# A change to a kernel

A Trainium2 kernel in Tile for eight cores. Each change is traced through the code before it is run; then its result is given, and at the end why.

## The inputs

From the reference program:

~~~python
kernel_name = 'mk_adj_resnorm_d2_adj_r2_677684'
~~~

The reference program's inputs, by name, type and shape, before any split over the cores:

~~~text
x: bfloat16 [4096, 128]
adj: bfloat16 [4096, 4096]
L0_gnn_W1: bfloat16 [128, 128]
L0_gnn_b1: bfloat16 [128]
L0_gnn_W2: bfloat16 [128, 128]
L0_gnn_b2: bfloat16 [128]
L1_gnn_ff0_w: bfloat16 [2, 128, 128]
L1_gnn_ff1_w: bfloat16 [2, 128, 128]
L1_gnn_attn_w: bfloat16 [2, 256]
L1_gnn_g1: bfloat16 [128]
L1_gnn_b1: bfloat16 [128]
L1_gnn_g2: bfloat16 [128]
L1_gnn_b2: bfloat16 [128]
~~~

## The kernel

This version passes the check below. Lines that stand in the diff are not repeated here, as marked.

~~~python
from concourse import mybir
# ... lines 2 to 7 stand in the diff
EPS = 1e-5
BOUND = 30.0
G8 = [list(range(8))]
def input_shard_spec():
    rows = (("core_a", "core_b", "hbm"), None)
# ... lines 13 to 294 stand in the diff
~~~

## The check

Each version is built for the chip and then run in the instruction-level simulator with its race detector on. The run must end, and the outputs must be finite and agree with the reference within bounds. A version can fail by a data race, a semaphore race, a deadlock, NaN or inf, wrong values, a read of memory that it has not written, or a refusal by the build. The simulator fills memory that was never written with NaN and refuses most reads of bytes that still belong to an earlier tile. Tile gives a tile its slot at its first write; tiles of one tag take their slots in the order in which the code first writes them, while other ready work may be reordered; a deadlock over slots is found when the kernel is built.

## Change 1, to the kernel above

~~~diff
--- before.py
+++ after.py
@@ -2,6 +2,7 @@
 import concourse.bass as bass
 from concourse.masks import make_identity
 BF = mybir.dt.bfloat16
+F16 = mybir.dt.float16
 F32 = mybir.dt.float32
 ALU = mybir.AluOpType
 ACTF = mybir.ActivationFunctionType
@@ -13,282 +14,459 @@
     return {"adj": rows, "x": rows}
 def kernel(tc, ins, outs):
     nc = tc.nc
-    out = outs[0]
+    with tc.sbuf_pool(name="sb", bufs=1) as sb, tc.psum_pool(name="ps", bufs=1) as ps:
+        with tc.manual_schedule():
+            body(tc, nc, ins, outs[0], sb, ps)
+def body(tc, nc, ins, out, sb, ps):
     V, S, T, P = nc.vector, nc.scalar, nc.tensor, nc.gpsimd
-    with tc.sbuf_pool(name="sb", bufs=1) as sb, tc.psum_pool(name="ps", bufs=1) as ps:
-        ident = sb.tile([128, 128], BF, name="ident")
-        make_identity(nc, ident[:])
-        identf = sb.tile([128, 128], F32, name="identf")
-        V.tensor_copy(identf[:], ident[:])
-        onesf = sb.tile([128, 128], F32, name="onesf")
-        V.memset(onesf[:], 1.0)
-        one1 = sb.tile([1, 128], BF, name="one1")
-        V.memset(one1[:], 1.0)
-        ceps = sb.tile([128, 1], F32, name="ceps")
-        V.memset(ceps[:], EPS)
-        ceps2 = sb.tile([128, 1], F32, name="ceps2")
-        V.memset(ceps2[:], EPS * EPS)
-        adjv = ins["adj"][:, :].rearrange("(p t) j -> t p j", t=4)
-        A = [sb.tile([128, 4096], BF, tag="big", bufs=4, name=f"A{t}") for t in range(4)]
-        for t in range(4):
-            for q in range(2):
-                nc.sync.dma_start(out=A[t][:, q * 2048:(q + 1) * 2048], in_=adjv[t][:, q * 2048:(q + 1) * 2048])
-        xs = sb.tile([128, 4, 128], BF, name="xs")
-        S.dma_start(out=xs[:], in_=ins["x"][:, :].rearrange("(p t) f -> p t f", t=4))
-        def load(name, src, shape):
-            tl = sb.tile(shape, BF, name=name)
-            S.dma_start(out=tl[:], in_=src)
-            return tl
-        W1 = load("W1", ins["L0_gnn_W1"][:, :], [128, 128])
-        W2 = load("W2", ins["L0_gnn_W2"][:, :], [128, 128])
-        ff0 = load("ff0", ins["L1_gnn_ff0_w"][:, :, :].rearrange("k c f -> c k f"), [128, 2, 128])
-        ff1 = load("ff1", ins["L1_gnn_ff1_w"][:, :, :].rearrange("k c f -> c k f"), [128, 2, 128])
-        cols = sb.tile([128, 9], BF, name="cols")
-        with nc.allow_non_contiguous_dma("small parameter columns"):
-            S.dma_start(out=cols[:, 0:4], in_=ins["L1_gnn_attn_w"][:, :].rearrange("k (s c) -> c (k s)", s=2))
-            for k, nm in enumerate(["L1_gnn_g1", "L1_gnn_b1", "L1_gnn_g2", "L1_gnn_b2", "L0_gnn_b1"]):
-                S.dma_start(out=cols[:, 4 + k:5 + k], in_=ins[nm][:].unsqueeze(1))
-        b2row = load("b2row", ins["L0_gnn_b2"][:].unsqueeze(0), [1, 128])
-        colf = sb.tile([128, 9], F32, name="colf")
-        V.tensor_copy(colf[:], cols[:])
-        g1c, b1c, g2c, b2c, bgc = (colf[:, 4 + k:5 + k] for k in range(5))
-        onesb = sb.tile([128, 128], BF, name="onesb")
-        V.memset(onesb[:], 1.0)
-        b1bc = sb.tile([128, 128], BF, name="b1bc")
-        V.tensor_scalar(b1bc[:], onesb[:], b1c, None, op0=ALU.mult)
-        b2bc = sb.tile([128, 128], BF, name="b2bc")
-        V.tensor_scalar(b2bc[:], onesb[:], b2c, None, op0=ALU.mult)
-        ff1g, ff1T, Wx, VsB = [], [], [], []
-        vd = sb.tile([128, 2], BF, name="vd")
-        kst = sb.tile([128, 4], F32, name="kst")
-        v0 = ps.tile([128, 4], F32, tag="sm", bufs=2, name="v0")
-        for h in range(2):
-            for s_ in range(2):
-                T.matmul(v0[:, 2 * h + s_:2 * h + s_ + 1], lhsT=ff0[:, h, :], rhs=cols[:, 2 * h + s_:2 * h + s_ + 1], start=True, stop=True, skip_group_check=True)
-        v0b = sb.tile([128, 4], BF, name="v0b")
-        V.tensor_copy(v0b[:], v0[:])
-        vg = sb.tile([128, 4], F32, name="vg")
-        V.tensor_scalar(vg[:], v0[:], g1c, None, op0=ALU.mult)
-        V.tensor_copy(vd[:], vg[:].rearrange("p (h s) -> p h s", s=2)[:, :, 1])
-        kps = ps.tile([128, 4], F32, tag="sm", bufs=2, name="kps")
-        T.matmul(kps[:], lhsT=b1bc[:], rhs=v0b[:], start=True, stop=True)
-        V.tensor_copy(kst[:], kps[:])
-        for h in range(2):
-            vb = sb.tile([128, 128], BF, name=f"VsB{h}")
-            V.tensor_scalar(vb[:], onesb[:], vg[:, 2 * h:2 * h + 1], None, op0=ALU.mult)
-            VsB.append(vb)
-            tp = ps.tile([128, 128], BF, tag="sm", bufs=2, name=f"ff0p{h}")
-            T.transpose(tp[:], ff0[:, h, :], ident[:])
-            f0T = sb.tile([128, 128], BF, name=f"f0T{h}")
-            V.tensor_copy(f0T[:], tp[:])
-            f0g = sb.tile([128, 128], F32, name=f"f0g{h}")
-            V.tensor_scalar(f0g[:], tp[:], g1c, None, op0=ALU.mult)
-            sel = sb.tile([128, 128], F32, name=f"sel{h}")
-            V.tensor_scalar(sel[:], onesf[:], identf[:, 127:128], None, op0=ALU.mult)
-            r127 = ps.tile([128, 128], F32, tag="sm", bufs=2, name=f"r127{h}")
-            T.matmul(r127[:], lhsT=sel[:], rhs=f0g[:], start=True, stop=True)
-            wf = sb.tile([128, 128], F32, name=f"wf{h}")
-            V.tensor_tensor(wf[:], f0g[:], r127[:], op=ALU.subtract)
-            bps = ps.tile([128, 128], F32, tag="sm", bufs=2, name=f"bps{h}")
-            T.matmul(bps[:], lhsT=b1bc[:], rhs=f0T[:], start=True, stop=True)
-            wx = sb.tile([128, 129], BF, name=f"wx{h}")
-            V.scalar_tensor_tensor(wx[:, 0:128], bps[:], identf[:, 127:128], wf[:], op0=ALU.mult, op1=ALU.add)
-            V.tensor_copy(wx[:, 128:129], identf[:, 127:128])
-            Wx.append(wx)
-            tp1 = ps.tile([128, 128], BF, tag="sm", bufs=2, name=f"ff1p{h}")
-            T.transpose(tp1[:], ff1[:, h, :], ident[:])
-            f1T = sb.tile([128, 128], BF, name=f"f1T{h}")
-            V.tensor_copy(f1T[:], tp1[:])
-            ff1T.append(f1T)
-            f1g = sb.tile([128, 128], BF, name=f"f1g{h}")
-            V.tensor_scalar(f1g[:], tp1[:], g2c, None, op0=ALU.mult)
-            ff1g.append(f1g)
-        b2p = ps.tile([128, 128], F32, tag="sm", bufs=2, name="b2p")
-        T.matmul(b2p[:], lhsT=one1[:], rhs=b2row[:], start=True, stop=True)
-        xb = sb.tile([128, 4, 128], F32, name="xb")
-        for t in range(4):
-            V.tensor_tensor(xb[:, t, :], xs[:, t, :], b2p[:], op=ALU.add)
-        AT = sb.tile([128, 32, 512], BF, name="AT")
-        rs = sb.tile([128, 4, 2], F32, name="rs")
-        junk = sb.tile([128, 2048], BF, name="junk")
-        dcol = sb.tile([128, 4], F32, name="dcol")
-        DRB = sb.tile([128, 512], F32, name="DRB")
-        xo = sb.tile([128, 4, 128], BF, name="xo")
-        X1 = [sb.tile([128, 8, 128], BF, name=f"X1_{t}") for t in range(4)]
-        X2 = [sb.tile([128, 8, 128], BF, name=f"X2_{t}") for t in range(4)]
-        X3 = [sb.tile([128, 8, 66], F32, name=f"X3_{t}") for t in range(4)]
-        Y = sb.tile([128, 8, 512], BF, name="Y")
-        ev = 0
+    SYNC = mybir.DependencyInfo(mybir.DependencyClass.Sync, mybir.DependencyReason.DATA)
+    def after(inst, dep):
+        tc.add_manual_dep(inst.ins, dep.ins.name, SYNC)
+    def psm(shape, name, dt=F32):
+        return ps.tile(shape, dt, tag="sm", bufs=2, name=name)
+    def ptp(shape, name, dt=F32):
+        return ps.tile(shape, dt, tag="tp", bufs=4, name=name)
+    xs = sb.tile([128, 4, 128], BF, name="xs")
+    S.dma_start(out=xs[:], in_=ins["x"][:, :].rearrange("(p t) f -> p t f", t=4))
+    adjv = ins["adj"][:, :].rearrange("(p t) j -> t p j", t=4)
+    A = [sb.tile([128, 4096], BF, tag="big", bufs=4, name=f"A{t}") for t in range(4)]
+    loads = {}
+    for t in range(4):
+        for q in range(2):
+            loads[t, q] = nc.sync.dma_start(out=A[t][:, q * 2048:(q + 1) * 2048], in_=adjv[t][:, q * 2048:(q + 1) * 2048])
+    def load(name, src, shape):
+        tl = sb.tile(shape, BF, name=name)
+        nc.sync.dma_start(out=tl[:], in_=src)
+        return tl
+    W1 = load("W1", ins["L0_gnn_W1"][:, :], [128, 128])
+    W2 = load("W2", ins["L0_gnn_W2"][:, :], [128, 128])
+    prow = sb.tile([9, 128], BF, name="prow")
+    nc.sync.dma_start(out=prow[0:1, :], in_=ins["L0_gnn_b1"][:].unsqueeze(0))
+    nc.sync.dma_start(out=prow[1:5, :], in_=ins["L1_gnn_attn_w"][:, :].rearrange("k (s c) -> (k s) c", s=2))
+    for k, nm in enumerate(["L1_gnn_g1", "L1_gnn_b1", "L1_gnn_g2", "L1_gnn_b2"]):
+        nc.sync.dma_start(out=prow[5 + k:6 + k, :], in_=ins[nm][:].unsqueeze(0))
+    ff0 = load("ff0", ins["L1_gnn_ff0_w"][:, :, :].rearrange("k c f -> c k f"), [128, 2, 128])
+    ff1 = load("ff1", ins["L1_gnn_ff1_w"][:, :, :].rearrange("k c f -> c k f"), [128, 2, 128])
+    b2b = load("b2b", ins["L0_gnn_b2"][:].unsqueeze(0).broadcast_to([128, 128]), [128, 128])
+    ident = sb.tile([128, 128], BF, name="ident")
+    make_identity(nc, ident[:])
+    S.preload_act_table_set("natural_log_exp_and_others")
+    identf = sb.tile([128, 128], F32, name="identf")
+    V.tensor_copy(identf[:], ident[:])
+    onesf = sb.tile([128, 128], F32, name="onesf")
+    V.memset(onesf[:], 1.0)
+    onesb = sb.tile([128, 128], BF, name="onesb")
+    V.memset(onesb[:], 1.0)
+    ceps = sb.tile([128, 4], F32, name="ceps")
+    V.memset(ceps[:, 0:1], EPS)
+    V.memset(ceps[:, 1:2], EPS * EPS)
+    V.memset(ceps[:, 2:3], 4 * EPS)
+    pid = V.partition_id()
+    nident = sb.tile([128, 128], F16, name="nident")
+    V.tensor_scalar(nident[:], ident[:], -1.0, 1.0, op0=ALU.mult, op1=ALU.add)
+    base = sb.tile([128, 128], F32, name="base")
+    V.tensor_scalar(base[:], identf[:], identf[:, 127:128], None, op0=ALU.subtract)
+    AT = sb.tile([128, 32, 512], BF, name="AT")
+    rs = sb.tile([128, 4, 2], F32, name="rs")
+    junk = sb.tile([128, 2048], BF, name="junk")
+    dcol = sb.tile([128, 4], F32, name="dcol")
+    xo = sb.tile([128, 4, 128], BF, name="xo")
+    X1 = [sb.tile([128, 8, 128], BF, name=f"X1_{t}") for t in range(4)]
+    X2 = [sb.tile([128, 8, 128], BF, name=f"X2_{t}") for t in range(4)]
+    X3 = [sb.tile([128, 8, 66], F32, name=f"X3_{t}") for t in range(4)]
+    Y = sb.tile([128, 8, 512], BF, name="Y")
+    def gather(cc, k, dst, src):
+        inc = cc.remote_dma_broadcast_einops(dst, src, remote_sem=cc.sems[k], repeat="R p f -> S p R f")
+        cc.wait_inc(cc.sems[k], inc, acquire=[dst])
+        return cc.last_trigger
+    zT = ps.tile([128, 512], F32, tag="agg", bufs=2, name="zT")
+    DRB = ps.tile([128, 512], F32, tag="agg", bufs=2, name="DRB")
+    DRS = sb.tile([128, 512], F32, name="DRS")
+    def own(k):
+        T.matmul(zT[:, k * 128:(k + 1) * 128], lhsT=xo[:, k, :], rhs=ident[:], start=(k == 0), stop=False, skip_group_check=True)
+    def gcn1(t, i0, i1):
+        for r in range(8):
+            T.matmul(zT[:, i0 * 128:i1 * 128], lhsT=X1[t][:, r, :], rhs=AT[:, t * 8 + r, i0 * 128:i1 * 128], start=False, stop=False, skip_group_check=True)
+    def drb(t):
+        T.matmul(DRB[:, t * 128:(t + 1) * 128], lhsT=onesf[:], rhs=dgs[t][:], start=True, stop=True, skip_group_check=True)
+        S.copy(DRS[:, t * 128:(t + 1) * 128], DRB[:, t * 128:(t + 1) * 128])
+    dgs = []
+    with tc.collective(replica_groups=G8, shared_outs=[x_[:] for x_ in X1], sems=4) as cc:
         for t in range(4):
             Av = A[t][:].rearrange("p (r q s) -> p s r q", r=8, s=4)
-            for q in range(2):
-                V.tensor_scalar(junk[:], A[t][:, q * 2048:(q + 1) * 2048], 1.0, 0.0, op0=ALU.mult, op1=ALU.add, accum_out=rs[:, t, q:q + 1])
-                for sp in range(2):
-                    tp = ps.tile([128, 2, 4, 128], BF, tag="tp", bufs=4, name="tp")
-                    for s_ in range(2):
-                        for r in range(4):
-                            T.transpose(tp[:, s_, r, :], Av[:, sp * 2 + s_, q * 4 + r, :], ident[:])
-                    dst = AT[:].rearrange("p (s r) i -> p s r i", r=8)[:, sp * 2:sp * 2 + 2, q * 4:q * 4 + 4, t * 128:(t + 1) * 128]
-                    if ev % 2 == 0:
-                        V.tensor_copy(dst, tp[:])
-                    else:
-                        S.copy(dst, tp[:])
-                    ev += 1
+            tps = {}
+            def trans(q, sp):
+                tp = ptp([128, 2, 4, 128], "tp", BF)
+                for s_ in range(2):
+                    for r in range(4):
+                        T.transpose(tp[:, s_, r, :], Av[:, sp * 2 + s_, q * 4 + r, :], ident[:])
+                dst = AT[:].rearrange("p (s r) i -> p s r i", r=8)[:, sp * 2:sp * 2 + 2, q * 4:q * 4 + 4, t * 128:(t + 1) * 128]
+                tps[q, sp] = (dst, tp[:])
             deg = sb.tile([128, 1], F32, name=f"deg{t}")
+            dm = sb.tile([128, 1], F32, name=f"dm{t}")
+            gm = sb.tile([128, 1], F32, name=f"gm{t}")
+            trans(0, 0)
+            trans(0, 1)
+            V.tensor_scalar(junk[:], A[t][:, 0:2048], 1.0, 0.0, op0=ALU.mult, op1=ALU.add, accum_out=rs[:, t, 0:1])
+            S.copy(*tps[0, 1])
+            if t == 3:
+                gcn1(1, 0, 3)
+            trans(1, 0)
+            S.copy(*tps[1, 0])
+            trans(1, 1)
+            V.tensor_scalar(junk[:], A[t][:, 2048:4096], 1.0, 0.0, op0=ALU.mult, op1=ALU.add, accum_out=rs[:, t, 1:2])
             V.scalar_tensor_tensor(deg[:], rs[:, t, 0:1], 1.0, rs[:, t, 1:2], op0=ALU.add, op1=ALU.add)
-            dm = sb.tile([128, 1], F32, name=f"dm{t}")
             V.tensor_scalar(dm[:], deg[:], 1e-18, None, op0=ALU.max)
-            gm = sb.tile([128, 1], F32, name=f"gm{t}")
-            V.tensor_scalar(gm[:], deg[:], 0.0, None, op0=ALU.is_gt)
             S.activation(dm[:], dm[:], ACTF.Ln)
             S.activation(dm[:], dm[:], ACTF.Exp, scale=-0.5)
+            S.copy(*tps[1, 1])
+            V.tensor_scalar(gm[:], deg[:], 0.0, None, op0=ALU.is_gt)
+            V.tensor_copy(*tps[0, 0])
             V.tensor_tensor(dcol[:, t:t + 1], dm[:], gm[:], op=ALU.mult)
             V.tensor_scalar(xo[:, t, :], xs[:, t, :], dcol[:, t:t + 1], None, op0=ALU.mult)
-        def gather(cc, k, dst, src):
-            inc = cc.remote_dma_broadcast_einops(dst, src, remote_sem=cc.sems[k], repeat="R p f -> S p R f")
-            cc.wait_inc(cc.sems[k], inc, acquire=[dst])
-        with tc.collective(replica_groups=G8, shared_outs=[x_[:] for x_ in X1], sems=4) as cc:
-            for t in range(4):
-                gather(cc, t, X1[t][:], xo[:, t, :])
-        for t in range(4):
+            trig = gather(cc, t, X1[t][:], xo[:, t, :])
             dg = sb.tile([128, 128], F32, name=f"dg{t}")
-            V.tensor_scalar(dg[:], identf[:], dcol[:, t:t + 1], None, op0=ALU.mult)
-            dp = ps.tile([128, 128], F32, tag="sm", bufs=2, name="dp")
-            T.matmul(dp[:], lhsT=onesf[:], rhs=dg[:], start=True, stop=True)
-            S.copy(DRB[:, t * 128:(t + 1) * 128], dp[:])
-        zT = ps.tile([128, 512], F32, tag="agg", bufs=2, name="zT")
-        for t in range(4):
-            T.matmul(zT[:, t * 128:(t + 1) * 128], lhsT=xo[:, t, :], rhs=ident[:], start=(t == 0), stop=False, skip_group_check=True)
-        for t in range(4):
-            for r in range(8):
-                T.matmul(zT[:], lhsT=X1[t][:, r, :], rhs=AT[:, t * 8 + r, :], start=False, stop=(t == 3 and r == 7), skip_group_check=True)
-        zs = sb.tile([128, 512], BF, name="zs")
-        V.tensor_tensor(zs[:], zT[:], DRB[:], op=ALU.mult)
-        hp = ps.tile([128, 512], F32, tag="sm", bufs=2, name="hp")
-        T.matmul(hp[:], lhsT=W1[:], rhs=zs[:], start=True, stop=True)
-        h1 = sb.tile([128, 512], BF, name="h1")
-        S.activation(h1[:], hp[:], ACTF.Relu, bias=bgc)
-        y2 = sb.tile([128, 4, 128], BF, name="y2")
-        for t in range(4):
-            yp = ps.tile([128, 128], F32, tag="sm", bufs=2, name="yp")
-            T.matmul(yp[:], lhsT=h1[:, t * 128:(t + 1) * 128], rhs=W2[:], start=True, stop=True)
-            V.tensor_scalar(y2[:, t, :], yp[:], dcol[:, t:t + 1], None, op0=ALU.mult)
-        with tc.collective(replica_groups=G8, shared_outs=[x_[:] for x_ in X2], sems=4) as cc:
-            for t in range(4):
-                gather(cc, t, X2[t][:], y2[:, t, :])
-        MK = [sb.tile([128, 8, 512], BF, tag="big", bufs=4, name=f"MK{t}") for t in range(4)]
-        pid = V.partition_id()
-        for t in range(4):
-            for k in range(2):
-                V.tensor_scalar(MK[t][:, k * 4:(k + 1) * 4, :], AT[:, t * 8 + k * 4:t * 8 + (k + 1) * 4, :], 0.0, None, op0=ALU.is_gt)
-            sl = MK[t][:, bass.ds(pid, 1), t * 128:(t + 1) * 128]
+            P.tensor_scalar(dg[:], identf[:], dcol[:, t:t + 1], None, op0=ALU.mult)
+            dgs.append(dg)
+            if t == 0:
+                after(loads[2, 1], trig)
+            if t == 1:
+                after(loads[3, 1], trig)
+            if t == 2:
+                for k in range(2):
+                    drb(k)
+                own(0)
+                own(1)
+                gcn1(0, 0, 3)
+    MK = {}
+    def masks(t):
+        add = t % 2 == 0
+        MK[t] = sb.tile([128, 8, 512], F16 if add else BF, tag="big", bufs=4, name=f"MK{t}")
+        for k in range(2):
+            src = AT[:, t * 8 + k * 4:t * 8 + (k + 1) * 4, :]
+            if add:
+                V.tensor_scalar(MK[t][:, k * 4:(k + 1) * 4, :], src, 0.0, -60000.0, op0=ALU.is_le, op1=ALU.mult)
+            else:
+                V.tensor_scalar(MK[t][:, k * 4:(k + 1) * 4, :], src, 0.0, None, op0=ALU.is_gt)
+        sl = MK[t][:, bass.ds(pid, 1), t * 128:(t + 1) * 128]
+        if add:
+            V.tensor_tensor(sl, sl, nident[:].unsqueeze(1), op=ALU.mult)
+        else:
             V.tensor_tensor(sl, sl, ident[:].unsqueeze(1), op=ALU.max)
-        o2 = [ps.tile([128, 128], F32, tag="tp", bufs=4, name=f"o2_{t}") for t in range(4)]
+    ctp = psm([128, 16], "ctp", BF)
+    T.transpose(ctp[:, 0:9], prow[:], ident[0:9, 0:9])
+    colf = sb.tile([128, 9], F32, name="colf")
+    S.copy(colf[:], ctp[:, 0:9])
+    cols = sb.tile([128, 4], BF, name="cols")
+    S.copy(cols[:], ctp[:, 1:5])
+    bgc = colf[:, 0:1]
+    g1c, b1c, g2c, b2c = (colf[:, 5 + k:6 + k] for k in range(4))
+    gcn1(2, 0, 3)
+    own(2)
+    for k in range(3):
+        gcn1(k, 3, 4)
+    own(3)
+    drb(2)
+    drb(3)
+    masks(0)
+    masks(1)
+    L = sb.tile([128, 128], BF, name="L")
+    P.tensor_scalar(L[:], base[:], g1c, None, op0=ALU.mult)
+    P.tensor_copy(L[:, 127:128], b1c)
+    b2bc = sb.tile([128, 128], BF, name="b2bc")
+    P.tensor_scalar(b2bc[:], onesb[:], b2c, None, op0=ALU.mult)
+    b1bc = sb.tile([128, 128], BF, name="b1bc")
+    P.tensor_scalar(b1bc[:], onesb[:], b1c, None, op0=ALU.mult)
+    y2 = sb.tile([128, 4, 128], BF, name="y2")
+    zs = [sb.tile([128, 128], BF, name=f"zs{i}") for i in range(4)]
+    h1 = [sb.tile([128, 128], BF, name=f"h1{i}") for i in range(4)]
+    yps = {}
+    def bl(i):
+        return slice(i * 128, (i + 1) * 128)
+    def g1m(i):
+        for r in range(8):
+            T.matmul(zT[:, bl(i)], lhsT=X1[3][:, r, :], rhs=AT[:, 24 + r, bl(i)], start=False, stop=(r == 7), skip_group_check=True)
+        V.tensor_tensor(zs[i][:], zT[:, bl(i)], DRS[:, bl(i)], op=ALU.mult)
+    def g1w1(i):
+        hp = psm([128, 128], "hp")
+        T.matmul(hp[:], lhsT=W1[:], rhs=zs[i][:], start=True, stop=True)
+        S.activation(h1[i][:], hp[:], ACTF.Relu, bias=bgc)
+    def g1w2(i):
+        yp = psm([128, 128], "yp")
+        T.matmul(yp[:], lhsT=h1[i][:], rhs=W2[:], start=True, stop=True)
+        V.tensor_scalar(y2[:, i, :], yp[:], dcol[:, i:i + 1], None, op0=ALU.mult)
+        gather(cc, i, X2[i][:], y2[:, i, :])
+    with tc.collective(replica_groups=G8, shared_outs=[x_[:] for x_ in X2], sems=4) as cc:
+        g1m(0)
+        g1m(1)
+        g1w1(0)
+        g1m(2)
+        g1w2(0)
+        g1w1(1)
+        g1m(3)
+        g1w2(1)
+        g1w1(2)
+        g1w2(2)
+        g1w1(3)
+        g1w2(3)
+    xb = sb.tile([128, 4, 128], F32, name="xb")
+    P.tensor_tensor(xb[:], xs[:], b2b[:].unsqueeze(1).broadcast_to([128, 4, 128]), op=ALU.add)
+    v0 = psm([128, 4], "v0")
+    for h in range(2):
+        for s_ in range(2):
+            T.matmul(v0[:, 2 * h + s_:2 * h + s_ + 1], lhsT=ff0[:, h, :], rhs=cols[:, 2 * h + s_:2 * h + s_ + 1], start=True, stop=True, skip_group_check=True)
+    v0b = sb.tile([128, 4], BF, name="v0b")
+    V.tensor_copy(v0b[:], v0[:])
+    vg = sb.tile([128, 4], F32, name="vg")
+    V.tensor_scalar(vg[:], v0[:], g1c, None, op0=ALU.mult)
+    vd = sb.tile([128, 2], BF, name="vd")
+    V.tensor_copy(vd[:], vg[:].rearrange("p (h s) -> p h s", s=2)[:, :, 1])
+    kps = psm([128, 4], "kps")
+    T.matmul(kps[:], lhsT=b1bc[:], rhs=v0b[:], start=True, stop=True)
+    kst = sb.tile([128, 4], F32, name="kst")
+    VsB = []
+    for h in range(2):
+        vb = sb.tile([128, 128], BF, name=f"VsB{h}")
+        V.tensor_scalar(vb[:], onesb[:], vg[:, 2 * h:2 * h + 1], None, op0=ALU.mult)
+        VsB.append(vb)
+    V.tensor_copy(kst[:], kps[:])
+    masks(2)
+    masks(3)
+    f0T, f1T, ff1g, Wx = [], [], [], []
+    for h in range(2):
+        tp = psm([128, 128], f"ff0p{h}", BF)
+        T.transpose(tp[:], ff0[:, h, :], ident[:])
+        f = sb.tile([128, 128], BF, name=f"f0T{h}")
+        S.copy(f[:], tp[:])
+        f0T.append(f)
+        tp1 = psm([128, 128], f"ff1p{h}", BF)
+        T.transpose(tp1[:], ff1[:, h, :], ident[:])
+        f = sb.tile([128, 128], BF, name=f"f1T{h}")
+        S.copy(f[:], tp1[:])
+        f1T.append(f)
+        f = sb.tile([128, 128], BF, name=f"f1g{h}")
+        S.activation(f[:], tp1[:], ACTF.Copy, scale=g2c)
+        ff1g.append(f)
+    for h in range(2):
+        wp = psm([128, 128], f"wp{h}")
+        T.matmul(wp[:], lhsT=L[:], rhs=f0T[h][:], start=True, stop=True)
+        wx = sb.tile([128, 129], BF, name=f"wx{h}")
+        S.copy(wx[:, 0:128], wp[:])
+        P.tensor_copy(wx[:, 128:129], ident[:, 127:128])
+        Wx.append(wx)
+    def stats(src, name):
+        st = sb.tile([128, V.BN_STATS_DIM], F32, name="st_" + name)
+        V.bn_stats(st[:], src)
+        mv = sb.tile([128, V.BN_AGGR_DIM], F32, name="mv_" + name)
+        V.bn_aggr(mv[:], st[:])
+        return mv
+    def rstd(mv, name, bias, scale=1.0):
+        ra = sb.tile([128, 1], F32, name=name)
+        S.activation(ra[:], mv[:, 1:2], ACTF.Ln, scale=scale, bias=bias)
+        S.activation(ra[:], ra[:], ACTF.Exp, scale=-0.5)
+        return ra
+    o2 = [ptp([128, 128], f"o2_{t}") for t in range(4)]
+    x1 = sb.tile([128, 4, 128], F32, name="x1")
+    xe = sb.tile([128, 4, 66], F32, name="xe")
+    xeb = xe[:].bitcast(BF)
+    xhT = sb.tile([128, 512], BF, name="xhT")
+    v_, mv_, rb_ = {}, {}, {}
+    def g2(t, i):
+        for r in range(8):
+            T.matmul(o2[i][:], lhsT=AT[:, t * 8 + r, bl(i)], rhs=X2[t][:, r, :], start=False, stop=(t == 3 and r == 7))
+    def ln_a(i):
+        v_[i] = sb.tile([128, 128], F32, name=f"v{i}")
+        V.scalar_tensor_tensor(v_[i][:], o2[i][:], dcol[:, i:i + 1], xb[:, i, :], op0=ALU.mult, op1=ALU.add)
+        mv_[i] = stats(v_[i][:], f"l1{i}")
+        ra = rstd(mv_[i], f"ra{i}", ceps[:, 1:2], 1.0 + EPS)
+        V.tensor_scalar(xeb[:, i, 0:128], v_[i][:], mv_[i][:, 0:1], ra[:], op0=ALU.subtract, op1=ALU.mult)
+    def ln_b(i):
+        tp = psm([128, 128], "xtp", BF)
+        T.transpose(tp[:], xeb[:, i, 0:128], ident[:])
+        S.copy(xhT[:, bl(i)], tp[:])
+        P.memset(xeb[:, i, 127:128], 1.0)
+    def ln_c(i):
+        tps = psm([128, 2], "tps")
+        T.matmul(tps[:], lhsT=xhT[:, bl(i)], rhs=vd[:], start=True, stop=True)
+        V.tensor_tensor(xe[:, i, 64:66], tps[:], kst[:].rearrange("p (h s) -> p h s", s=2)[:, :, 1], op=ALU.add)
+        gather(cc, i, X3[i][:], xe[:, i, :])
+    for i in range(4):
+        T.matmul(o2[i][:], lhsT=ident[:], rhs=y2[:, i, :], start=True, stop=False)
+    for i in range(4):
+        g2(0, i)
+    with tc.collective(replica_groups=G8, shared_outs=[x_[:] for x_ in X3], sems=4) as cc:
         for i in range(4):
-            T.matmul(o2[i][:], lhsT=ident[:], rhs=y2[:, i, :], start=True, stop=False)
-        for t in range(4):
-            for i in range(4):
-                for r in range(8):
-                    T.matmul(o2[i][:], lhsT=AT[:, t * 8 + r, i * 128:(i + 1) * 128], rhs=X2[t][:, r, :], start=False, stop=(t == 3 and r == 7))
-        x1 = sb.tile([128, 4, 128], F32, name="x1")
-        xh = sb.tile([128, 4, 128], BF, name="xh")
-        xe = sb.tile([128, 4, 66], F32, name="xe")
-        xeb = xe[:].bitcast(BF)
-        xhT = sb.tile([128, 512], BF, name="xhT")
-        def stats(src, name):
-            st = sb.tile([128, V.BN_STATS_DIM], F32, name="st_" + name)
-            V.bn_stats(st[:], src)
-            mv = sb.tile([128, V.BN_AGGR_DIM], F32, name="mv_" + name)
-            V.bn_aggr(mv[:], st[:])
-            return mv
-        for i in range(4):
-            v = sb.tile([128, 128], F32, name=f"v{i}")
-            V.scalar_tensor_tensor(v[:], o2[i][:], dcol[:, i:i + 1], xb[:, i, :], op0=ALU.mult, op1=ALU.add)
-            mv = stats(v[:], f"l1{i}")
-            ra = sb.tile([128, 1], F32, name=f"ra{i}")
-            S.activation(ra[:], mv[:, 1:2], ACTF.Ln, scale=1.0 + EPS, bias=ceps2[:])
-            S.activation(ra[:], ra[:], ACTF.Exp, scale=-0.5)
-            rb = sb.tile([128, 1], F32, name=f"rb{i}")
-            S.activation(rb[:], mv[:, 1:2], ACTF.Ln, bias=ceps[:])
-            S.activation(rb[:], rb[:], ACTF.Exp, scale=-0.5)
-            V.tensor_scalar(xh[:, i, :], v[:], mv[:, 0:1], ra[:], op0=ALU.subtract, op1=ALU.mult)
-            V.tensor_scalar(x1[:, i, :], v[:], mv[:, 0:1], rb[:], op0=ALU.subtract, op1=ALU.mult)
-            V.tensor_copy(xeb[:, i, 0:127], xh[:, i, 0:127])
-            V.memset(xeb[:, i, 127:128], 1.0)
-            tp = ps.tile([128, 128], BF, tag="sm", bufs=2, name="xtp")
-            T.transpose(tp[:], xh[:, i, :], ident[:])
-            S.copy(xhT[:, i * 128:(i + 1) * 128], tp[:])
-            tps = ps.tile([128, 2], F32, tag="sm", bufs=2, name="tps")
-            T.matmul(tps[:], lhsT=xhT[:, i * 128:(i + 1) * 128], rhs=vd[:], start=True, stop=True)
-            V.tensor_tensor(xe[:, i, 64:66], tps[:], kst[:].rearrange("p (h s) -> p h s", s=2)[:, :, 1], op=ALU.add)
-        with tc.collective(replica_groups=G8, shared_outs=[x_[:] for x_ in X3], sems=4) as cc:
-            for t in range(4):
-                gather(cc, t, X3[t][:], xe[:, t, :])
-        R = []
+            g2(1, i)
+            if i:
+                ln_b(i - 1)
+            g2(2, i)
+            if i:
+                ln_c(i - 1)
+            g2(3, i)
+            ln_a(i)
+        ln_b(3)
+        ln_c(3)
+        SH, R = [], []
         for h in range(2):
-            sp_ = ps.tile([128, 512], F32, tag="sm", bufs=2, name="sps")
+            sp_ = psm([128, 512], "sps")
             T.matmul(sp_[:], lhsT=VsB[h][:], rhs=xhT[:], start=True, stop=True)
-            sm = sb.tile([128, 512], F32, name=f"sm{h}")
-            V.tensor_scalar(sm[:], sp_[:], kst[:, 2 * h:2 * h + 1], BOUND, op0=ALU.add, op1=ALU.min)
+            sh = sb.tile([128, 512], F16, name=f"sh{h}")
+            V.tensor_scalar(sh[:], sp_[:], kst[:, 2 * h:2 * h + 1], BOUND, op0=ALU.add, op1=ALU.min)
+            SH.append(sh)
             rr = sb.tile([128, 512], BF, name=f"rr{h}")
-            S.activation(rr[:], sm[:], ACTF.Exp, scale=0.99)
+            S.activation(rr[:], sh[:], ACTF.Exp, scale=0.99)
             R.append(rr)
-        agg = [ps.tile([128, 512], F32, tag="agg", bufs=2, name=f"agg{h}") for h in range(2)]
-        for t in range(4):
-            tv = X3[t][:, :, 64:66]
-            ve = sb.tile([128, 8, 2], F32, name=f"ve{t}")
-            S.activation(ve[:], tv, ACTF.Exp)
-            ce = sb.tile([128, 8, 2], F32, name=f"ce{t}")
-            S.activation(ce[:], tv, ACTF.Exp, scale=-0.99)
-            for r in range(8):
-                w = sb.tile([128, 2, 512], BF, tag="w", bufs=4, name="w")
-                for h in range(2):
-                    V.tensor_scalar(w[:, h, :], R[h][:], ce[:, r, h:h + 1], ve[:, r, h:h + 1], op0=ALU.max, op1=ALU.mult)
-                wm = sb.tile([128, 2, 512], BF, tag="wm", bufs=4, name="wm")
-                V.tensor_tensor(wm[:], w[:], MK[t][:, r, :].unsqueeze(1).broadcast_to([128, 2, 512]), op=ALU.mult)
-                for h in range(2):
-                    T.matmul(agg[h][:], lhsT=X3[t][:, r, 0:64].bitcast(BF), rhs=wm[:, h, :], start=(t == 0 and r == 0), stop=(t == 3 and r == 7))
-        aggs = []
-        for h in range(2):
-            a_ = sb.tile([128, 512], BF, name=f"aggs{h}")
-            S.copy(a_[:], agg[h][:])
-            aggs.append(a_)
-        yo = sb.tile([128, 4, 128], BF, name="yo")
-        for i in range(4):
-            q = ps.tile([128, 2, 128], F32, tag="tp", bufs=4, name="q")
-            for h in range(2):
-                ap = ps.tile([128, 129], F32, tag="sm", bufs=2, name="ap")
-                T.matmul(ap[:], lhsT=aggs[h][:, i * 128:(i + 1) * 128], rhs=Wx[h][:], start=True, stop=True)
-                rec = sb.tile([128, 1], F32, name=f"rec{i}{h}")
-                V.reciprocal(rec[:], ap[:, 128:129])
-                v2 = sb.tile([128, 128], F32, name=f"v2{i}{h}")
-                V.scalar_tensor_tensor(v2[:], ap[:, 0:128], rec[:], x1[:, i, :], op0=ALU.mult, op1=ALU.add)
-                mv = stats(v2[:], f"l2{i}{h}")
-                ra = sb.tile([128, 1], F32, name=f"rc{i}{h}")
-                S.activation(ra[:], mv[:, 1:2], ACTF.Ln, bias=ceps[:])
-                S.activation(ra[:], ra[:], ACTF.Exp, scale=-0.5)
-                xn2 = sb.tile([128, 128], BF, name=f"xn2{i}{h}")
-                V.tensor_scalar(xn2[:], v2[:], mv[:, 0:1], ra[:], op0=ALU.subtract, op1=ALU.mult)
-                tp = ps.tile([128, 128], BF, tag="sm", bufs=2, name="x2tp")
-                T.transpose(tp[:], xn2[:], ident[:])
-                x2T = sb.tile([128, 128], BF, name=f"x2T{i}{h}")
-                S.copy(x2T[:], tp[:])
-                T.matmul(q[:, h, :], lhsT=x2T[:], rhs=ff1g[h][:], start=(h == 0), stop=False, skip_group_check=True)
-                T.matmul(q[:, h, :], lhsT=b2bc[:], rhs=ff1T[h][:], start=False, stop=True, skip_group_check=True)
-            en = sb.tile([128, 2, 128], F32, name=f"en{i}")
-            V.tensor_scalar(en[:], q[:], 0.0, None, op0=ALU.min)
-            S.activation(en[:], en[:], ACTF.Exp)
-            el = sb.tile([128, 2, 128], F32, name=f"el{i}")
-            V.scalar_tensor_tensor(el[:], q[:], 0.0, en[:], op0=ALU.max, op1=ALU.add)
-            es = sb.tile([128, 128], F32, name=f"es{i}")
-            V.tensor_tensor(es[:], el[:, 0, :], el[:, 1, :], op=ALU.add)
-            v3 = sb.tile([128, 128], F32, name=f"v3{i}")
-            V.scalar_tensor_tensor(v3[:], es[:], 0.5, x1[:, i, :], op0=ALU.mult, op1=ALU.add)
-            mv = stats(v3[:], f"l3{i}")
-            ra = sb.tile([128, 1], F32, name=f"rd{i}")
-            S.activation(ra[:], mv[:, 1:2], ACTF.Ln, bias=ceps[:])
-            S.activation(ra[:], ra[:], ACTF.Exp, scale=-0.5)
-            V.tensor_scalar(yo[:, i, :], v3[:], mv[:, 0:1], ra[:], op0=ALU.subtract, op1=ALU.mult)
-        with tc.collective(replica_groups=G8, shared_outs=[Y[:]], sems=1) as cc:
-            gather(cc, 0, Y[:], yo[:].rearrange("p t f -> p (t f)"))
-        nc.sync.dma_start(out=out[:, :].rearrange("(r p t) f -> p r (t f)", r=8, t=4), in_=Y[:])
+    ve, ce, nt = {}, {}, {}
+    def prep(t):
+        tv = X3[t][:, :, 64:66]
+        if t % 2 == 0:
+            nt[t] = sb.tile([128, 8, 2], F32, name=f"nt{t}")
+            V.tensor_scalar(nt[t][:], tv, -1.0, None, op0=ALU.mult)
+        else:
+            ve[t] = sb.tile([128, 8, 2], F32, name=f"ve{t}")
+            S.activation(ve[t][:], tv, ACTF.Exp)
+            ce[t] = sb.tile([128, 8, 2], F32, name=f"ce{t}")
+            S.activation(ce[t][:], tv, ACTF.Exp, scale=-0.99)
+    agg = [ps.tile([128, 512], F32, tag="agg", bufs=2, name=f"agg{h}") for h in range(2)]
+    nmm = [0, 0]
+    def mm(h, t, r, w):
+        T.matmul(agg[h][:], lhsT=X3[t][:, r, 0:64].bitcast(BF), rhs=w, start=(nmm[h] == 0), stop=(nmm[h] == 31))
+        nmm[h] += 1
+    def unit_e(h, k):
+        t, r0 = 2 * (k // 2), 4 * (k % 2)
+        z = sb.tile([128, 4, 512], F16, tag="z", bufs=4, name="z")
+        for j in range(4):
+            V.tensor_scalar(z[:, j, :], SH[h][:], nt[t][:, r0 + j, h:h + 1], None, op0=ALU.max)
+        P.dma_start(out=z[:], in_=MK[t][:, r0:r0 + 4, :], accum_op=ALU.add)
+        return (h, t, r0, z)
+    def unit_e2(e):
+        h, t, r0, z = e
+        we = sb.tile([128, 4, 512], BF, tag="we", bufs=2, name="we")
+        for j in range(4):
+            S.activation(we[:, j, :], z[:, j, :], ACTF.Exp, scale=0.99, bias=X3[t][:, r0 + j, 64 + h:65 + h])
+            mm(h, t, r0 + j, we[:, j, :])
+    def unit_t(h, k, pool):
+        t, r0 = 1 + 2 * (k // 4), 2 * (k % 4)
+        w = sb.tile([128, 2, 512], BF, tag="w", bufs=4, name="w")
+        for j in range(2):
+            V.tensor_scalar(w[:, j, :], R[h][:], ce[t][:, r0 + j, h:h + 1], ve[t][:, r0 + j, h:h + 1], op0=ALU.max, op1=ALU.mult)
+        wm = sb.tile([128, 2, 512], BF, tag="wm", bufs=4, name="wm")
+        (P if pool else V).tensor_tensor(wm[:], w[:], MK[t][:, r0:r0 + 2, :], op=ALU.mult)
+        return (h, t, r0, wm)
+    def unit_t2(u):
+        h, t, r0, wm = u
+        for j in range(2):
+            mm(h, t, r0 + j, wm[:, j, :])
+    for t in range(4):
+        prep(t)
+    e = {}
+    u = {}
+    def E(h, k):
+        e[h, k] = unit_e(h, k)
+    def F(h, k):
+        unit_e2(e[h, k])
+    def TT(h, k, pool=False):
+        u[h, k] = unit_t(h, k, pool)
+    def M(h, k):
+        unit_t2(u[h, k])
+    E(0, 0); E(0, 1)
+    TT(0, 0, True); TT(0, 1); M(0, 1)
+    E(0, 2)
+    F(0, 0)
+    TT(0, 2, True); TT(0, 3); M(0, 0); M(0, 3)
+    E(0, 3)
+    F(0, 1)
+    TT(0, 4, True); TT(0, 5); M(0, 2); M(0, 5)
+    E(1, 0)
+    F(0, 2)
+    TT(0, 6, True); TT(0, 7); M(0, 4); M(0, 7)
+    E(1, 1)
+    F(0, 3)
+    TT(1, 0, True); TT(1, 1); M(0, 6); M(1, 1)
+    acc = sb.tile([128, 4, 128], F32, name="acc")
+    yo = sb.tile([128, 4, 128], BF, name="yo")
+    o = {}
+    def out_a(h, i):
+        a_ = sb.tile([128, 128], BF, name=f"aggs{h}{i}")
+        S.copy(a_[:], agg[h][:, bl(i)])
+        ap = ptp([128, 129], "ap")
+        T.matmul(ap[:], lhsT=a_[:], rhs=Wx[h][:], start=True, stop=True)
+        rec = sb.tile([128, 1], F32, name=f"rec{i}{h}")
+        V.reciprocal(rec[:], ap[:, 128:129])
+        v2 = sb.tile([128, 128], F32, name=f"v2{i}{h}")
+        V.scalar_tensor_tensor(v2[:], ap[:, 0:128], rec[:], x1[:, i, :], op0=ALU.mult, op1=ALU.add)
+        mv = stats(v2[:], f"l2{i}{h}")
+        ra = rstd(mv, f"rc{i}{h}", ceps[:, 0:1])
+        o[h, i] = (v2, mv, ra)
+    def out_b(h, i):
+        v2, mv, ra = o[h, i]
+        xn2 = sb.tile([128, 128], BF, name=f"xn2{i}{h}")
+        V.tensor_scalar(xn2[:], v2[:], mv[:, 0:1], ra[:], op0=ALU.subtract, op1=ALU.mult)
+        tp = psm([128, 128], "x2tp", BF)
+        T.transpose(tp[:], xn2[:], ident[:])
+        x2T = sb.tile([128, 128], BF, name=f"x2T{i}{h}")
+        S.copy(x2T[:], tp[:])
+        q = ptp([128, 128], "q")
+        T.matmul(q[:], lhsT=b2bc[:], rhs=f1T[h][:], start=True, stop=False)
+        T.matmul(q[:], lhsT=x2T[:], rhs=ff1g[h][:], start=False, stop=True)
+        en = sb.tile([128, 128], F32, name=f"en{i}{h}")
+        S.activation(en[:], q[:], ACTF.Exp)
+        o[h, i] = (q, en)
+    def out_c(h, i):
+        q, en = o[h, i]
+        el = sb.tile([128, 128], F32, name=f"el{i}{h}")
+        if h == 0:
+            V.scalar_tensor_tensor(el[:], q[:], 0.0, acc[:, i, :], op0=ALU.max, op1=ALU.add)
+            V.scalar_tensor_tensor(acc[:, i, :], en[:], 1.0, el[:], op0=ALU.min, op1=ALU.add)
+            return
+        V.scalar_tensor_tensor(el[:], q[:], 0.0, acc[:, i, :], op0=ALU.max, op1=ALU.add)
+        v3 = sb.tile([128, 128], F32, name=f"v3{i}")
+        V.scalar_tensor_tensor(v3[:], en[:], 1.0, el[:], op0=ALU.min, op1=ALU.add)
+        mv = stats(v3[:], f"l3{i}")
+        o[h, i] = (v3, mv, rstd(mv, f"rd{i}", ceps[:, 2:3]))
+    def out_d(i):
+        v3, mv, ra = o[1, i]
+        V.tensor_scalar(yo[:, i, :], v3[:], mv[:, 0:1], ra[:], op0=ALU.subtract, op1=ALU.mult)
+    for i in range(4):
+        rb = rstd(mv_[i], f"rb{i}", ceps[:, 0:1])
+        V.tensor_scalar(x1[:, i, :], v_[i][:], mv_[i][:, 0:1], rb[:], op0=ALU.subtract, op1=ALU.mult)
+    P.tensor_scalar(acc[:], x1[:], 2.0, None, op0=ALU.mult)
+    E(1, 2)
+    F(1, 0)
+    TT(1, 2, True); TT(1, 3); M(1, 0); M(1, 3)
+    for i in range(4):
+        out_a(0, i)
+    E(1, 3)
+    F(1, 1)
+    TT(1, 4, True); TT(1, 5); M(1, 2); M(1, 5)
+    for i in range(4):
+        out_b(0, i)
+    F(1, 2)
+    TT(1, 6, True); TT(1, 7); M(1, 4); M(1, 7)
+    for i in range(4):
+        out_c(0, i)
+    F(1, 3)
+    M(1, 6)
+    Yv = Y[:].rearrange("p r (t f) -> p r t f", t=4)
+    ov = out[:, :].rearrange("(r p t) f -> p r (t f)", r=8, t=4)
+    with tc.collective(replica_groups=G8, shared_outs=[Y[:]], sems=2) as cc:
+        out_a(1, 0)
+        out_a(1, 1)
+        out_b(1, 0)
+        out_a(1, 2)
+        out_b(1, 1)
+        out_a(1, 3)
+        out_b(1, 2)
+        out_c(1, 0)
+        out_b(1, 3)
+        out_c(1, 1)
+        out_d(0)
+        out_c(1, 2)
+        out_d(1)
+        gather(cc, 0, Y[:, :, 0:256], yo[:, 0:2, :].rearrange("p t f -> p (t f)"))
+        out_c(1, 3)
+        out_d(2)
+        out_d(3)
+        gather(cc, 1, Y[:, :, 256:512], yo[:, 2:4, :].rearrange("p t f -> p (t f)"))
+    nc.sync.dma_start(out=ov[:, :, 0:256], in_=Y[:, :, 0:256])
+    nc.sync.dma_start(out=ov[:, :, 256:512], in_=Y[:, :, 256:512])
~~~

### Trace

1. Hunks in order.
   - Header: adds `F16`.
   - Body: everything moves under `tc.manual_schedule()` into `body`, with helpers `after`, `psm` (tag sm, 2 banks) and `ptp` (tag tp, 4 banks). Tag agg holds 2, so 8 PSUM banks in all.
   - Parameters: `prow` [9,128] and one transpose replace the column DMAs.
   - GCN1: gathers move into the adjacency loop, `zT` and `DRB` take the agg slots, and two `add_manual_dep` edges are added.
   - Masks: F16 additive for t=0,2; BF multiplicative for t=1,3.
   - Layers: GCN2 is interleaved with layer norm and the X3 gathers.
   - Attention: unit_e (accumulating DMA plus Exp) and unit_t, with tags z(4), we(2), w(4), wm(4).
   - Output: per-block pipeline; Y goes in two gathers (sems=2).

2. Can the transposes starve tag tp? Each t writes (0,0),(0,1),(1,0),(1,1), four BF tiles of 2·4·128·2 = 2048 B. `S.copy(*tps[0, 1])`, the two later S copies and `V.tensor_copy(*tps[0, 0])` all precede the first transpose of t+1, so all four releases come earlier in code order.

3. Does `zT` accumulate correctly with its pieces out of order? At t==2 comes `own(0)` with start=True, then `own(1)`, then `gcn1(0,0,3)`. The Trainium skill, on PSUM, says a first matmul clears the bits of the whole 2 KiB bank, and a later unflagged matmul overwrites clear columns. Block 2 is therefore overwritten by the first r and then added to; `own(2)` adds later. Block 3 starts with `gcn1(0,3,4)` on clear bits. No second start touches this bank. `DRB` is the other bank, with single matmuls only.

4. Are the AT bytes there? `gcn1(0, 0, 3)` reads columns 0:384 at t==2, after that iteration's four copies; columns 384:512 are read only after t=3. `gcn1(1,0,3)` at t==3 reads X1[1], acquired by its wait_inc at t==1.

5. Do the manual edges close a loop? `after(loads[2, 1], trig)` ties a load to the trigger of gather 0. That trigger needs xo[0], hence A[0] (loads 0,0 and 0,1, ahead on sync) and `xs`, loaded on the scalar queue. W1, prow and the rest behind it on sync are not needed by gather 0. Likewise loads[3,1] and gather 1, which needs A[1]. As a run-time wait there is no cycle. Read in the other direction, the gather would wait for a load that depends on nothing later, also acyclic. The load is traced before its trigger, and how the builder treats an edge to a later trace is not shown; this stays as risk.

6. Parameter columns: the transpose gives ctp columns 0..8 = b1, four attention columns, g1, b1, g2, b2. `colf[:, 5 + k:6 + k]` and `cols` from 1:5 match. The odd count 9 spills a zero into column 9, inside the 16-wide tile. The read at a 2-byte offset of PSUM is element aligned, hence legal.

7. Does `L` reproduce the old `Wx`? base[c,m] = δ(c,m) − δ(c,127). Times g1 and contracted with f0T this gives g[m]f0T[m] − g[127]f0T[127]; column 127 is replaced by b1, giving b1·f0T. Both agree with the removed `wf`/`bps` code. Column 128 is again the row-127 selector.

8. Mask algebra: the old weight is max(e^{.99s}, e^{−.99t})·e^t = exp(.99·max(s,−t)+t). unit_e forms max(SH, nt), adds 0 or −60000, and takes Exp with scale .99 and bias X3. −60000 fits fp16 and the masked Exp is 0. The diagonal is cleared by `nident`. fp16 keeps values near 1 to about 5e-4; at the bound of 30 the error is about one percent, relative and shared across the ratio's terms.

9. Accumulating DMA: it is issued from `P`, the only queue the skill allows for accumulate, with F16 on both sides so no cast. Rows hold 4·512 = 2048 elements, contiguous. V writes z before it and S reads after; Tile orders both through z. Units live at the same time use different slots.

10. Attention slots: z peaks at three (E00, E01, E02; F00 releases one before E03). wm holds at most three: TT00 remains while 02 and 03 are written, then M00. agg counts: per head 4 F·4 + 8 M·2 = 32, matching `stop=(nmm[h] == 31)`. Every M and F index appears once for each head. agg reuses the DRB and zT slots, whose last readers are the DRS copies and the zs products, both earlier.

11. Output slots in tp: ap10, ap11, q10, ap12, q11, ap13, q12, q13. When q12 is first written, q10 and q11 are live and all four ap tiles have been read by `v2`, so two slots are free. A strict rotation would want q10's slot, but allocation is from a free pool. For head 0, four q tiles follow four consumed ap tiles and are released by out_c(0,i) before out_a(1,0).

12. LN and `xe`: 128 BF columns are written, transposed, then `P.memset(xeb[:, i, 127:128], 1.0)`; 64:66 is filled by V before the gather. All 66 words are written. `P.memset` follows the transpose's read as a tracked WAR.

13. Final norm: acc = 2·x1, plus both elu terms without −1, equals 2·v3 plus a constant. The norm removes the constant, and 4·EPS in `ceps[:, 2:3]` matches the doubled scale. `en` is now exp(q) unclamped; q is a normalised row times weights, far below fp32's limit near 88 for ordinary weights.

14. Engine legality: new `P` operands (dg, L, b1bc, xb, acc, wm and others) are all SBUF. V reads at most one PSUM tensor each time. The ACT bias from X3 is a [128,1] fp32 column.

15. Space: A/MK 32768, AT 32768, X1–X3 and Y 33024, z/we/w/wm 40960, and all the rest about 60000, total near 199,500 bytes against about 212,990. It fits with some 13 KB spare.

16. Cross-core: X1, X2 and X3 are each gathered once per k on a separate semaphore; Y halves use sems 0 and 1 and disjoint columns. Compute now sits inside the collective contexts, but every dependence except step 5's points back in code order.

17. Weighing: no step yields a fault. The riskiest new access is the accumulating DMA into z with its fp16 mask, closed by `P.dma_start(out=z[:], in_=MK[t][:, r0:r0 + 4, :], accum_op=ALU.add)` standing between the V write and the S read. Remaining doubt is the builder's treatment of the manual edges. The forecast is a pass.

Verdict before the run: it passes the check (chance of passing: 71 in 100).

### Result

The version passed the check.

## Why change 1 passed

A near version read memory that it had not written, or went out of bounds:

~~~text
concourse.bass_interp.WorkerFailure: Worker process crashed during simulation: 1 (exit code 1), 3 (exit code 1), 5 (exit code 1), 6 (exit code 1), 7 (exit code 1), 8 (exit code 1)
Worker 1 raised RuntimeError: Attempt to read data for sbuf tensor AT_155 (id: 24) accessed memory that's partially uninitialized
(The other workers' errors are in this exception's `raised`, and on stderr.)
~~~

From that version to this one:

~~~diff
--- before.py
+++ after.py
@@ -83,13 +83,9 @@
     DRB = ps.tile([128, 512], F32, tag="agg", bufs=2, name="DRB")
     DRS = sb.tile([128, 512], F32, name="DRS")
-    def gcn1(t):
-        if t == 0:
-            for k in range(2):
-                T.matmul(zT[:, k * 128:(k + 1) * 128], lhsT=xo[:, k, :], rhs=ident[:], start=(k == 0), stop=False, skip_group_check=True)
-        if t == 1:
-            for k in range(2, 4):
-                T.matmul(zT[:, k * 128:(k + 1) * 128], lhsT=xo[:, k, :], rhs=ident[:], start=False, stop=False, skip_group_check=True)
+    def own(k):
+        T.matmul(zT[:, k * 128:(k + 1) * 128], lhsT=xo[:, k, :], rhs=ident[:], start=(k == 0), stop=False, skip_group_check=True)
+    def gcn1(t, i0, i1):
         for r in range(8):
-            T.matmul(zT[:], lhsT=X1[t][:, r, :], rhs=AT[:, t * 8 + r, :], start=False, stop=False, skip_group_check=True)
+            T.matmul(zT[:, i0 * 128:i1 * 128], lhsT=X1[t][:, r, :], rhs=AT[:, t * 8 + r, i0 * 128:i1 * 128], start=False, stop=False, skip_group_check=True)
     def drb(t):
         T.matmul(DRB[:, t * 128:(t + 1) * 128], lhsT=onesf[:], rhs=dgs[t][:], start=True, stop=True, skip_group_check=True)
@@ -115,5 +111,5 @@
             S.copy(*tps[0, 1])
             if t == 3:
-                gcn1(1)
+                gcn1(1, 0, 3)
             trans(1, 0)
             S.copy(*tps[1, 0])
@@ -140,5 +136,7 @@
                 for k in range(2):
                     drb(k)
-                gcn1(0)
+                own(0)
+                own(1)
+                gcn1(0, 0, 3)
     MK = {}
     def masks(t):
@@ -164,5 +162,9 @@
     bgc = colf[:, 0:1]
     g1c, b1c, g2c, b2c = (colf[:, 5 + k:6 + k] for k in range(4))
-    gcn1(2)
+    gcn1(2, 0, 3)
+    own(2)
+    for k in range(3):
+        gcn1(k, 3, 4)
+    own(3)
     drb(2)
     drb(3)
~~~

The easiest place to break is starting GCN1 before all of `AT` exists. Iteration t fills only columns `t * 128:(t + 1) * 128` of `AT`, for all 32 source slices. At `t == 2` columns 0 to 383 are written, and 384 to 511 are not written until t = 3.

The near version called `gcn1(0)` there, and its matmul took `rhs=AT[:, t * 8 + r, :]`, all 512 columns. Nothing had yet written the last 128, so no earlier write existed to wait for. The message names `AT_155` as "partially uninitialized". The first such read in traced order is that call; `gcn1(1)` at `t == 3`, issued before that iteration's remaining copies, has the same fault, and its `k = 3` matmul also reads `xo[:, 3, :]` before that iteration writes it. The message names only `AT_155`; moving `own(3)` behind the loop removes the second fault too.

Here `gcn1(0, 0, 3)` and `gcn1(1, 0, 3)` read only `i0 * 128:i1 * 128`, columns 0 to 383. The last block is read by `gcn1(k, 3, 4)` after the loop. The rule comes from the message and the code: a slice must be written, in traced order, before it is read.

Splitting the sum also keeps accumulation sound. Only `own(0)` carries start, before any other matmul into `zT`; by the Trainium skill on PSUM it clears the whole bank's bits, so blocks 2 and 3 overwrite on their first write and add afterwards.

On a chip. No chip run of this version is shown, and a pass in the simulator leaves that open.

The trace in hindsight. Step 4 decided it: at `t == 2` columns 0:384 are read after that iteration's copies, and 384:512 only after t = 3. Step 3 covered the accumulation order that the split creates. One sentence in step 3 is too wide: "No second start touches this bank" is false for the whole kernel, since `agg` takes the same two slots and its matmuls use `start=(nmm[h] == 0)`; none does so before the last read of `zT`. The pass settles step 5's doubt that the build might reject or deadlock on the two manual edges, and shows that tag tp of step 11 did not deadlock. It does not tell a free pool from a strict rotation, since q10's readers need nothing from q12 and a wait of q12 on q10 need not fail. Step 15's "all the rest about 60000" was an estimate, and the build found space.

To carry over. When a consumer is moved into the loop that fills its operand, compare the exact slice it reads with the slices written by that iteration, and check that a piece left for later still meets the right accumulate bits.
